# A change to a kernel

A Trainium2 kernel in Tile for eight cores. Each change is traced through the code before it is run; then its result is given, and at the end why.

## The inputs

From the reference program:

~~~python
kernel_name = 'mk_recurrent_d1_jaxref_r8_281d79'
~~~

The reference program's inputs, by name, type and shape, before any split over the cores:

~~~text
L0_attn_x: bfloat16 [16, 256, 128]
L0_attn_Wq: bfloat16 [128, 128]
L0_attn_Aq: bfloat16 [128, 8]
L0_attn_Bq: bfloat16 [8, 128]
L0_attn_Wk: bfloat16 [128, 128]
L0_attn_Ak: bfloat16 [128, 8]
L0_attn_Bk: bfloat16 [8, 128]
L0_attn_Wv: bfloat16 [128, 128]
L0_attn_Av: bfloat16 [128, 8]
L0_attn_Bv: bfloat16 [8, 128]
L0_attn_Wp: bfloat16 [128, 128]
L0_ffn_W1: bfloat16 [8, 128, 512]
L0_ffn_b1: bfloat16 [8, 512]
L0_ffn_W2: bfloat16 [8, 512, 128]
L0_ffn_b2: bfloat16 [8, 128]
L0_ffn_Wr: bfloat16 [128, 8]
L0_ffn_br: bfloat16 [8]
~~~

## The kernel

This version passes the check below. Lines that stand in the diff are not repeated here, as marked.

~~~python
import numpy as np
import ml_dtypes
import concourse.bass as bass
import concourse.tile as tile
# ... lines 5 to 25 stand in the diff
    psel = np.zeros((128, 512))
    for g in range(4):
        for r in range(4):
            for d in range(8):
# ... lines 30 to 59 stand in the diff
        tc.psum_pool(name="pa", bufs=2) as pa,
        tc.psum_pool(name="pf", bufs=2) as pf,
        tc.psum_pool(name="py", bufs=1) as py,
        tc.psum_pool(name="pm", bufs=1) as pm,
# ... lines 64 to 178 stand in the diff
        nc.tensor.matmul(prl[:, 4], ones[:], wr[:], start=True, stop=True)
# ... lines 180 to 199 stand in the diff
        for c in range(4):
            nc.tensor.matmul(
                pidx[:, c // 2, c % 2], _bc(idx[:, c : c + 1], 1, 128), ident, start=True, stop=True
            )
        idxb = s.tile([128, 2, 256], BF, name="idxb")
# ... lines 205 to 352 stand in the diff
                            inc += bin(get_dma_mask_from_physical(ph, phys0)).count("1")
                        cc.wait_entry_barrier(synchronizes=[every[:]])
                        cc.wait_inc(cc.sems[b], inc, acquire=[every[:]])
                    else:
# ... lines 357 to 363 stand in the diff
                            routing_id=pa0.rid,
                            dma_engine_mask=get_dma_mask_from_physical(me, phys0),
                        )
        nc.sync.dma_start(out=orow[:, 0:2], in_=res[:].rearrange("p b c d -> p b (c d)"))
        ev = every[:].rearrange("p r b f -> p (r b) f")
        nc.sync.dma_start(out=orow[:, 2:9], in_=ev[:, 0:7])
        nc.scalar.dma_start(out=orow[:, 9:16], in_=ev[:, 7:14])
~~~

## The check

Each version is built for the chip and then run in the instruction-level simulator with its race detector on. The run must end, and the outputs must be finite and agree with the reference within bounds. A version can fail by a data race, a semaphore race, a deadlock, NaN or inf, wrong values, a read of memory that it has not written, or a refusal by the build. The simulator fills memory that was never written with NaN and refuses most reads of bytes that still belong to an earlier tile. Tile gives a tile its slot at its first write; tiles of one tag take their slots in the order in which the code first writes them, while other ready work may be reordered; a deadlock over slots is found when the kernel is built.

## Change 1, to the kernel above

~~~diff
--- before.py
+++ after.py
@@ -5,21 +5,20 @@
 from concourse import mybir
 from concourse.libnrt import PhysicalAddress, get_dma_mask_from_physical, logical_to_physical_core_id
 BF = mybir.dt.bfloat16
+F16 = mybir.dt.float16
 F32 = mybir.dt.float32
-FR = mybir.dt.float32r
 ACTF = mybir.ActivationFunctionType
 OP = mybir.AluOpType
 AX = mybir.AxisListType
 NEG = -1.0e30
+MROW = 11
+MSC = 64.0
 def input_shard_spec():
     return {"L0_attn_x": (("core_a", "core_b", "hbm"), None, None)}
 def _bc(ap, axis, n):
     shape = list(ap.shape)
     shape[axis] = n
     return ap.broadcast_to(shape)
-def _round_bits(v, bits):
-    m, e = np.frexp(v)
-    return np.ldexp(np.round(m * 2.0**bits) / 2.0**bits, e)
 def _consts():
     ident = np.eye(128)
     mask = np.where(np.arange(128)[None, :] > np.arange(128)[:, None], NEG, 0.0)
@@ -30,30 +29,29 @@
                 psel[(4 * g + r) * 8 + d, g * 128 + 32 * r + d] = 1.0
     jt = np.zeros((128, 256))
     for p in range(128):
-        if p % 32 in (8, 9):
+        if p % 32 in (8, 9, 10):
             jt[p] = np.arange(256)
-    sel = np.zeros((128, 8))
-    for p in range(128):
-        if p % 32 < 8:
-            sel[p, p % 32] = 1.0
-    cb = np.concatenate([ident, mask, psel, jt, sel, mask.T], axis=1).astype(ml_dtypes.bfloat16)
+        if p % 32 == MROW:
+            jt[p] = MSC
     start = 2.0 ** (-(2.0 ** (-(4 - 3))))
     slopes = [np.float32(start * start**i) for i in range(16)]
     al = np.zeros((128, 4), np.float32)
     for g in range(4):
         for r in range(4):
-            s = float(slopes[4 * g + r])
-            hi = _round_bits(s, 11)
-            al[32 * r + 8, g] = -hi
-            al[32 * r + 9, g] = -(s - hi)
-    return cb, al
+            s = np.float32(slopes[4 * g + r])
+            for k in range(3):
+                part = np.float32(s.astype(ml_dtypes.bfloat16))
+                al[32 * r + 8 + k, g] = -part
+                s = np.float32(s - part)
+    rank = np.tile(8.0 - np.arange(8), (128, 1))
+    return np.concatenate([ident, mask, mask, mask.T, mask.T, psel, jt, al, rank], axis=1).astype(ml_dtypes.bfloat16)
 def kernel(tc, ins, outs):
     nc = tc.nc
     x_d = ins["L0_attn_x"]
     out = outs[0]
-    cb_np, al_np = _consts()
+    cb_np = _consts()
     cb_d = nc.inline_tensor(cb_np, name="cb")
-    al_d = nc.inline_tensor(al_np, name="al")
+    NCB = cb_np.shape[1]
     with (
         tc.sbuf_pool(name="s", bufs=1) as s,
         tc.sbuf_pool(name="w", bufs=2) as w,
@@ -64,115 +62,121 @@
     ):
         x = s.tile([128, 2, 2, 128], BF, name="x")
         nc.sync.dma_start(out=x[:], in_=x_d[:, :, :].rearrange("b (p c) d -> p b c d", c=2))
-        cb = s.tile([128, 1160], BF, name="cb")
+        cb = s.tile([128, NCB], BF, name="cb")
         nc.scalar.dma_start(out=cb[:], in_=cb_d[:, :])
-        wq = {}
-        eng = {"q": nc.sync, "k": nc.scalar, "v": nc.sync, "p": nc.scalar}
-        for n in "qkvp":
-            wq[n] = s.tile([128, 128], BF, name="w" + n)
-            eng[n].dma_start(out=wq[n][:], in_=ins["L0_attn_W" + n][:, :])
-        la, lb = {}, {}
-        for n in "qkv":
-            la[n] = s.tile([128, 8], BF, name="la" + n)
-            nc.gpsimd.dma_start(out=la[n][:], in_=ins["L0_attn_A" + n][:, :])
-            lb[n] = s.tile([8, 128], BF, name="lb" + n)
-            nc.gpsimd.dma_start(out=lb[n][:], in_=ins["L0_attn_B" + n][:, :])
-        al = s.tile([128, 4], F32, name="al")
-        nc.gpsimd.dma_start(out=al[:], in_=al_d[:, :])
+        la = s.tile([128, 3, 32], BF, name="la")
+        nc.vector.memset(la[:], 0.0)
+        wqkv = s.tile([128, 3, 128], BF, name="wqkv")
+        wp = s.tile([128, 128], BF, name="wp")
+        lb = s.tile([128, 128], BF, name="lb")
+        aeng = [nc.sync, nc.scalar, nc.gpsimd]
+        beng = [nc.sync, nc.scalar, nc.gpsimd]
+        for i, n in enumerate("qkv"):
+            aeng[i].dma_start(out=la[:, i, 0:8], in_=ins["L0_attn_A" + n][:, :])
+            beng[i].dma_start(out=lb[32 * i : 32 * i + 8, :], in_=ins["L0_attn_B" + n][:, :])
+            (nc.sync, nc.scalar, nc.sync)[i].dma_start(out=wqkv[:, i], in_=ins["L0_attn_W" + n][:, :])
         wr = s.tile([128, 8], BF, name="wr")
         nc.gpsimd.dma_start(out=wr[:], in_=ins["L0_ffn_Wr"][:, :])
         br = s.tile([128, 8], BF, name="br")
         nc.gpsimd.dma_start(out=br[:], in_=_bc(ins["L0_ffn_br"][:].unsqueeze(0), 0, 128))
         b1 = s.tile([8, 512], BF, name="b1")
-        nc.gpsimd.dma_start(out=b1[:], in_=ins["L0_ffn_b1"][:, :])
+        nc.sync.dma_start(out=b1[:], in_=ins["L0_ffn_b1"][:, :])
         b2 = s.tile([8, 128], BF, name="b2")
-        nc.gpsimd.dma_start(out=b2[:], in_=ins["L0_ffn_b2"][:, :])
+        nc.scalar.dma_start(out=b2[:], in_=ins["L0_ffn_b2"][:, :])
         w1 = s.tile([128, 8, 512], BF, name="w1")
         w2 = s.tile([128, 8, 4, 128], BF, name="w2")
         for h in range(2):
             es = slice(4 * h, 4 * h + 4)
             nc.sync.dma_start(out=w1[:, es], in_=ins["L0_ffn_W1"][es].rearrange("e d h -> d e h"))
             nc.sync.dma_start(out=w2[:, es], in_=ins["L0_ffn_W2"][es].rearrange("e (p c) d -> p e c d", c=4))
+        nc.sync.dma_start(out=wp[:], in_=ins["L0_attn_Wp"][:, :])
         ident = cb[:, 0:128]
-        maskb = cb[:, 128:256]
-        psel = cb[:, 256:768]
-        jt = cb[:, 768:1024]
-        sel = cb[:, 1024:1032]
-        maskbT = cb[:, 1032:1160]
-        every = s.tile([128, 7, 2, 256], BF, name="every")
-        nc.gpsimd.memset(every[:], 0.0)
-        ones = s.tile([128, 128], BF, name="ones")
-        nc.gpsimd.memset(ones[:], 1.0)
-        identr = s.tile([128, 128], FR, name="identr")
-        nc.vector.tensor_copy(identr[:], ident)
+        mask2 = cb[:, 128:384].rearrange("p (n c) -> p n c", c=128)
+        maskT2 = cb[:, 384:640].rearrange("p (n c) -> p n c", c=128)
+        psel = cb[:, 640:1152]
+        jt = cb[:, 1152:1408]
+        alb = cb[:, 1408:1412]
+        rank = cb[:, 1412:1420]
+        tiny = s.tile([128, 4], F32, name="tiny")
+        mhalf = s.tile([128, 4], F32, name="mhalf")
+        wz = s.tile([128, 512], BF, name="wz")
+        nc.vector.memset(tiny[:], 1.0)
+        nc.vector.memset(wz[:], 0.0)
+        nc.gpsimd.memset(mhalf[:], -0.5)
+        tiny2 = s.tile([128, 4], F32, name="tiny2")
+        nc.gpsimd.tensor_tensor(tiny2[:], tiny[:], mhalf[:], OP.pow)
+        tiny3 = s.tile([128, 4], F32, name="tiny3")
+        nc.scalar.activation(tiny3[:], tiny[:], ACTF.Exp)
+        pz = py.tile([128, 512], F32, name="pz", tag="y")
+        for _ in range(8):
+            nc.tensor.matmul(pz[:], wz[:, 0:128], wz[:], start=True, stop=True)
+        al = s.tile([128, 4], F32, name="al")
+        nc.vector.tensor_copy(al[:], alb)
         st = s.tile([128, 4, 6], F32, name="st")
         mv = s.tile([128, 4, 2], F32, name="mv")
         rstd = s.tile([128, 4], F32, name="rstd")
-        xn = s.tile([128, 4, 128], FR, name="xn")
+        xn = s.tile([128, 4, 128], F16, name="xn")
         xc = x[:].rearrange("p b c d -> p (b c) d")
         for c in range(4):
             nc.vector.bn_stats(st[:, c], xc[:, c])
         for c in range(4):
             nc.vector.bn_aggr(mv[:, c], st[:, c])
         ve = s.tile([128, 4], F32, name="ve")
-        mhalf = s.tile([128, 4], F32, name="mhalf")
-        nc.gpsimd.memset(mhalf[:], -0.5)
         nc.vector.tensor_scalar(ve[:], mv[:, :, 1], 1e-5, None, OP.add)
         nc.gpsimd.tensor_tensor(rstd[:], ve[:], mhalf[:], OP.pow)
         for c in range(4):
             nc.vector.tensor_scalar(xn[:, c], xc[:, c], mv[:, c, 0:1], rstd[:, c : c + 1], OP.subtract, OP.mult)
         xT = s.tile([128, 4, 128], BF, name="xT")
-        pt = pm.tile([128, 4, 128], BF, name="pt", tag="m")
+        pt = pf.tile([128, 4, 128], BF, name="pt", tag="f")
         for c in range(4):
             nc.tensor.transpose(pt[:, c], xc[:, c], ident)
         nc.scalar.copy(xT[:], pt[:])
-        xnT = s.tile([128, 2, 256], FR, name="xnT")
-        xnTb = s.tile([128, 2, 256], BF, name="xnTb")
-        pt = pm.tile([128, 2, 2, 128], F32, name="pt", tag="m")
-        for c in range(4):
-            nc.tensor.matmul(pt[:, c // 2, c % 2], xn[:, c], identr[:], start=True, stop=True)
-        for b in range(2):
-            nc.scalar.copy(xnT[:, b].rearrange("d (p c) -> d p c", c=2), pt[:, b].rearrange("d c p -> d p c"))
-        nc.vector.tensor_copy(xnTb[:], xnT[:])
-        wT = {}
-        for n in "qkv":
-            cols = 128 if n == "v" else 512
-            rhs = ident if n == "v" else psel
-            ps = pf.tile([8, 512], F32, name="pla", tag="f")
-            nc.tensor.matmul(ps[:, :cols], la[n][:], rhs, start=True, stop=True)
-            lat = w.tile([8, 512], BF, name="lat")
-            nc.vector.tensor_scalar(lat[:, :cols], ps[:, :cols], 2.0, None, OP.mult)
-            ps = pf.tile([128, 512], F32, name="pw", tag="f")
-            nc.tensor.matmul(ps[:, :cols], wq[n][:], rhs, start=True, stop=False)
-            nc.tensor.matmul(ps[:, :cols], lb[n][:], lat[:, :cols], start=False, stop=True)
-            wT[n] = s.tile([128, cols], FR, name="wT" + n)
-            nc.scalar.activation(wT[n][:], ps[:, :cols], ACTF.Copy, scale=(1.0 / np.sqrt(8.0) if n == "q" else 1.0))
-        wpT = s.tile([128, 128], BF, name="wpT")
-        ps = pf.tile([128, 128], BF, name="pwp", tag="f")
-        nc.tensor.transpose(ps[:], wq["p"][:], ident)
-        nc.vector.tensor_scalar(wpT[:], ps[:], 0.5, None, OP.mult)
+        aT = s.tile([96, 128], BF, name="aT")
+        ps = pf.tile([96, 128], BF, name="paT", tag="f")
+        nc.tensor.transpose(ps[:], la[:].rearrange("p n r -> p (n r)"), ident)
+        nc.scalar.activation(aT[:], ps[:], ACTF.Copy, scale=2.0)
+        ps = pm.tile([128, 3, 128], F32, name="pab", tag="m")
+        for i in range(3):
+            nc.tensor.matmul(ps[:, i], aT[32 * i : 32 * i + 8, :], lb[32 * i : 32 * i + 8, :], start=True, stop=True)
+        we = s.tile([128, 3, 128], F16, name="we")
+        nc.vector.tensor_tensor(we[:], ps[:], wqkv[:], OP.add)
+        xnT = s.tile([128, 2, 256], F16, name="xnT")
+        ptn = pm.tile([128, 2, 2, 128], F32, name="ptn", tag="m")
+        for c in range(4):
+            nc.tensor.matmul(ptn[:, c // 2, c % 2], xn[:, c], ident, start=True, stop=True)
+        pw = pa.tile([128, 2, 512], F32, name="pw", tag="a")
+        nc.tensor.matmul(pw[:, 0], we[:, 0], psel, start=True, stop=True)
+        nc.tensor.matmul(pw[:, 1], we[:, 1], psel, start=True, stop=True)
+        pwv = pf.tile([128, 128], F32, name="pwv", tag="f")
+        nc.tensor.matmul(pwv[:], we[:, 2], ident, start=True, stop=True)
+        wqT = s.tile([128, 512], F16, name="wqT")
+        wkT = s.tile([128, 512], F16, name="wkT")
+        wvT = s.tile([128, 128], F16, name="wvT")
+        nc.scalar.activation(wqT[:], pw[:, 0], ACTF.Copy, scale=1.0 / np.sqrt(8.0))
+        nc.scalar.copy(wkT[:], pw[:, 1])
+        nc.scalar.copy(wvT[:], pwv[:])
+        nc.scalar.copy(xnT[:, 0].rearrange("d (p c) -> d p c", c=2), ptn[:, 0].rearrange("d c p -> d p c"))
+        nc.vector.tensor_copy(xnT[:, 1].rearrange("d (p c) -> d p c", c=2), ptn[:, 1].rearrange("d c p -> d p c"))
         xnT2 = xnT[:].rearrange("d b t -> d (b t)")
         qT, kT = [], []
         for g in range(4):
-            ps = pf.tile([128, 512], F32, name="pq", tag="f")
-            nc.tensor.matmul(ps[:], wT["q"][:, g * 128 : g * 128 + 128], xnT2, start=True, stop=True)
-            qg = s.tile([128, 2, 256], FR, name=f"qT{g}")
-            nc.scalar.activation(qg[:].rearrange("p b t -> p (b t)"), ps[:], ACTF.Identity, bias=al[:, g : g + 1])
+            ps = pa.tile([128, 2, 512], F32, name="pqk", tag="a")
+            nc.tensor.matmul(ps[:, 0], wqT[:, g * 128 : g * 128 + 128], xnT2, start=True, stop=True)
+            nc.tensor.matmul(ps[:, 1], wkT[:, g * 128 : g * 128 + 128], xnT2, start=True, stop=True)
+            qg = s.tile([128, 2, 256], F16, name=f"qT{g}")
+            nc.scalar.activation(qg[:].rearrange("p b t -> p (b t)"), ps[:, 0], ACTF.Identity, bias=al[:, g : g + 1])
+            kg = s.tile([128, 2, 256], F16, name=f"kT{g}")
+            nc.vector.tensor_tensor(
+                kg[:], ps[:, 1].rearrange("p (b t) -> p b t", b=2), _bc(jt.unsqueeze(1), 1, 2), OP.add
+            )
             qT.append(qg)
-            ps = pf.tile([128, 512], F32, name="pk", tag="f")
-            nc.tensor.matmul(ps[:], wT["k"][:, g * 128 : g * 128 + 128], xnT2, start=True, stop=True)
-            kg = s.tile([128, 2, 256], FR, name=f"kT{g}")
-            nc.vector.tensor_tensor(
-                kg[:], ps[:].rearrange("p (b t) -> p b t", b=2), _bc(jt.unsqueeze(1), 1, 2), OP.add
-            )
             kT.append(kg)
-        v1 = s.tile([128, 4, 16, 9], BF, name="v1")
-        nc.gpsimd.memset(v1[:], 1.0)
-        ps = pm.tile([128, 4, 128], F32, name="pv", tag="m")
-        for c in range(4):
-            nc.tensor.matmul(ps[:, c], xnT2[:, c * 128 : c * 128 + 128], wT["v"][:], start=True, stop=True)
-        for c in range(4):
-            nc.scalar.copy(v1[:, c, :, 0:8], ps[:, c].rearrange("p (h d) -> p h d", d=8))
+        ones = s.tile([128, 128], BF, name="ones")
+        nc.gpsimd.memset(ones[:], 1.0)
+        nm = [s.tile([128, 2, 4, 32], BF, name=f"nm{b}") for b in range(2)]
+        mT = [s.tile([128, 2, 128], F16, name=f"mT{i}") for i in range(4)]
+        for b in range(2):
+            nc.gpsimd.memset(nm[b][:], 0.0)
         prl = pm.tile([128, 5, 8], F32, name="prl", tag="m")
         for c in range(4):
             nc.tensor.matmul(prl[:, c], xT[:, c], wr[:], start=True, stop=True)
@@ -180,20 +184,15 @@
         lg = s.tile([128, 5, 8], F32, name="lg")
         nc.vector.tensor_copy(lg[:], prl[:])
         lgc = s.tile([128, 4, 8], F32, name="lgc")
-        for c in range(4):
-            nc.vector.scalar_tensor_tensor(lgc[:, c], lg[:, 4], mv[:, c, 0:1], lg[:, c], OP.mult, OP.subtract)
-        nrs = s.tile([128, 4], F32, name="nrs")
-        nc.vector.tensor_scalar(nrs[:], rstd[:], -1.0, None, OP.mult)
-        for c in range(4):
-            nc.vector.scalar_tensor_tensor(lgc[:, c], lgc[:, c], nrs[:, c : c + 1], br[:], OP.mult, OP.add)
+        nc.vector.tensor_tensor(lgc[:], _bc(mv[:, :, 0:1], 2, 8), _bc(lg[:, 4:5], 1, 4), OP.mult)
+        nc.vector.tensor_tensor(lgc[:], lg[:, 0:4], lgc[:], OP.subtract)
+        nc.vector.tensor_tensor(lgc[:], lgc[:], _bc(rstd[:].unsqueeze(2), 2, 8), OP.mult)
+        nc.vector.tensor_tensor(lgc[:], lgc[:], _bc(br[:].unsqueeze(1), 1, 4), OP.add)
         lmx = s.tile([128, 4], F32, name="lmx")
         nc.vector.tensor_reduce(lmx[:], lgc[:], axis=AX.X, op=OP.max)
         eqm = s.tile([128, 4, 8], F32, name="eqm")
         nc.vector.tensor_tensor(eqm[:], lgc[:], _bc(lmx[:].unsqueeze(2), 2, 8), OP.is_equal)
-        rank = s.tile([128, 8], F32, name="rank")
-        for e in range(8):
-            nc.gpsimd.memset(rank[:, e : e + 1], float(8 - e))
-        nc.vector.tensor_tensor(eqm[:], eqm[:], _bc(rank[:].unsqueeze(1), 1, 4), OP.mult)
+        nc.vector.tensor_tensor(eqm[:], eqm[:], _bc(rank.unsqueeze(1), 1, 4), OP.mult)
         idx = s.tile([128, 4], BF, name="idx")
         nc.vector.tensor_reduce(idx[:], eqm[:], axis=AX.X, op=OP.max)
         pidx = pm.tile([128, 2, 2, 128], F32, name="pidx", tag="m")
@@ -205,148 +204,193 @@
         for b in range(2):
             nc.scalar.copy(idxb[:, b].rearrange("d (p c) -> d p c", c=2), pidx[:, b].rearrange("d c p -> d p c"))
         b1T = s.tile([128, 4, 8], F32, name="b1T")
-        ps = pm.tile([128, 4, 8], F32, name="pb1", tag="m")
-        b1v = b1[:].rearrange("e (p c) -> e p c", c=4)
-        for c in range(4):
-            nc.tensor.matmul(ps[:, c], b1v[:, :, c], ident[0:8, 0:8], start=True, stop=True)
-        nc.vector.tensor_copy(b1T[:], ps[:])
         xm = s.tile([128, 8, 512], BF, name="xm")
-        xnTb2 = xnTb[:].rearrange("d b t -> d (b t)")
         idxb2 = idxb[:].rearrange("d b t -> d (b t)")
-        for e in range(8):
+        def ffn_bias():
+            ps = pf.tile([128, 4, 8], F32, name="pb1", tag="f")
+            b1v = b1[:].rearrange("e (p c) -> e p c", c=4)
+            for c in range(4):
+                nc.tensor.matmul(ps[:, c], b1v[:, :, c], ident[0:8, 0:8], start=True, stop=True)
+            nc.scalar.copy(b1T[:], ps[:])
+        def ffn_mask(e):
             mk = w.tile([128, 512], BF, name="mk")
             nc.vector.tensor_scalar(mk[:], idxb2, float(8 - e), None, OP.is_equal)
-            nc.gpsimd.tensor_tensor(xm[:, e], mk[:], xnTb2, OP.mult)
+            nc.gpsimd.tensor_tensor(xm[:, e], mk[:], xnT2, OP.mult)
+        v1 = s.tile([128, 4, 16, 9], F16, name="v1")
+        nc.gpsimd.memset(v1[:], 1.0)
+        def vproj():
+            ps = pm.tile([128, 4, 128], F32, name="pv", tag="m")
+            for c in range(4):
+                nc.tensor.matmul(ps[:, c], xnT2[:, c * 128 : c * 128 + 128], wvT[:], start=True, stop=True)
+            nc.scalar.copy(v1[:, :, :, 0:8], ps[:].rearrange("p c (h d) -> p c h d", d=8))
+        wpT = s.tile([128, 128], BF, name="wpT")
+        def wp_prep():
+            ps = pf.tile([128, 128], BF, name="pwp", tag="f")
+            nc.tensor.transpose(ps[:], wp[:], ident)
+            nc.scalar.activation(wpT[:], ps[:], ACTF.Copy, scale=0.5)
         yT = py.tile([128, 512], F32, name="yT", tag="y")
-        state = {"n": 0}
-        def ffn(e):
+        hq = []
+        def ffn_up(n):
+            e, c = divmod(n, 4)
             w1v = w1[:, e].rearrange("d (p c) -> d p c", c=4)
-            for c in range(4):
-                ps = pf.tile([128, 512], F32, name="ph", tag="f")
-                nc.tensor.matmul(ps[:], w1v[:, :, c], xm[:, e], start=True, stop=True)
-                h = w.tile([128, 512], BF, name="h", bufs=4)
-                if e < 6:
-                    nc.scalar.activation(h[:], ps[:], ACTF.Relu, bias=b1T[:, c, e : e + 1])
-                else:
-                    nc.vector.tensor_scalar(h[:], ps[:], b1T[:, c, e : e + 1], 0.0, OP.add, OP.max)
-                nc.tensor.matmul(yT[:], w2[:, e, c], h[:], start=(e == 0 and c == 0), stop=False)
-            if e == 7:
+            ps = pf.tile([128, 512], F32, name="ph", tag="f")
+            nc.tensor.matmul(ps[:], w1v[:, :, c], xm[:, e], start=True, stop=True)
+            h = w.tile([128, 512], BF, name="h", bufs=4)
+            if n % 5 < 3:
+                nc.scalar.activation(h[:], ps[:], ACTF.Relu, bias=b1T[:, c, e : e + 1])
+            else:
+                nc.vector.tensor_scalar(h[:], ps[:], b1T[:, c, e : e + 1], 0.0, OP.add, OP.max)
+            hq.append((e, c, h))
+        def ffn_down():
+            e, c, h = hq.pop(0)
+            nc.tensor.matmul(yT[:], w2[:, e, c], h[:], start=(e == 0 and c == 0), stop=False)
+            if e == 7 and c == 3:
                 ob = _bc(ones[0:8, 0:1], 1, 512)
                 nc.tensor.matmul(yT[:], b2[:], ob, start=False, stop=True)
-        nm = [s.tile([128, 4, 32], BF, name=f"nm{b}") for b in range(2)]
-        mT = [s.tile([128, 128], BF, name=f"mT{b}") for b in range(2)]
-        for b in range(2):
-            nc.gpsimd.memset(nm[b][:], 0.0)
-        def pass1(b, g):
-            m3 = mx[b]
-            for rr in range(2):
-                S = pa.tile([128, 2, 512], F32, name="S", tag="a")
-                for k in range(2):
-                    r = 2 * rr + k
-                    q = qT[g][32 * r : 32 * r + 10, b]
-                    kk = kT[g][32 * r : 32 * r + 10, b]
-                    nc.tensor.matmul(S[:, k, 0:128], q[:, 0:128], kk[:, 0:128], start=True, stop=False, skip_group_check=True)
-                    nc.tensor.matmul(S[:, k, 128:384], q[:, 128:256], kk[:, 0:256], start=False, stop=False, skip_group_check=True)
-                for k in range(2):
-                    nc.tensor.matmul(S[:, k, 0:128], ident, maskb, start=False, stop=False, skip_group_check=True)
-                    nc.tensor.matmul(S[:, k, 256:384], ident, maskb, start=False, stop=True, skip_group_check=True)
-                nc.vector.tensor_reduce(
-                    m3[:, g, 2 * rr : 2 * rr + 2, :],
-                    S[:, :, 0:384].rearrange("p k (n c) -> p k n c", c=128),
-                    axis=AX.X,
-                    op=OP.max,
+        mx = [s.tile([128, 4, 4, 3], F32, name=f"mx{b}") for b in range(2)]
+        def rows(n):
+            b, g, rr = n // 8, (n // 2) % 4, n % 2
+            return b, g, rr
+        def pass1(n):
+            b, g, rr = rows(n)
+            S = pa.tile([128, 2, 512], F32, name="S", tag="a")
+            for k in range(2):
+                r = 2 * rr + k
+                q = qT[g][32 * r : 32 * r + MROW, b]
+                kk = kT[g][32 * r : 32 * r + MROW, b]
+                nc.tensor.matmul(S[:, k, 0:128], q[:, 0:128], kk[:, 0:128], start=True, stop=False, skip_group_check=True)
+                nc.tensor.matmul(S[:, k, 128:384], q[:, 128:256], kk[:, 0:256], start=True, stop=False, skip_group_check=True)
+            for k in range(2):
+                dg = S[:, k].rearrange("p (n c) -> p n c", c=128)[:, 0:4:2][:, 0:2]
+                nc.tensor.matmul(dg, ident, mask2, start=False, stop=True, skip_group_check=True)
+            nc.vector.tensor_reduce(
+                mx[b][:, g, 2 * rr : 2 * rr + 2, :],
+                S[:, :, 0:384].rearrange("p k (n c) -> p k n c", c=128),
+                axis=AX.X,
+                op=OP.max,
+            )
+        def fold(b, hf):
+            i = 2 * b + hf
+            gs = slice(2 * hf, 2 * hf + 2)
+            nmv = nm[b][:, :, :, gs].rearrange("p q r g -> p q g r")
+            nc.vector.tensor_copy(nmv[:, 0], mx[b][:, gs, :, 0])
+            nc.vector.tensor_tensor(nmv[:, 1], mx[b][:, gs, :, 1], mx[b][:, gs, :, 2], OP.max)
+            ps = pf.tile([128, 2, 128], BF, name="pmT", tag="f")
+            for q in range(2):
+                nc.tensor.transpose(ps[:, q], nm[b][:, q].rearrange("p r i -> p (r i)"), ident)
+            nc.scalar.activation(mT[i][:], ps[:], ACTF.Copy, scale=-1.0 / MSC)
+            for g in range(2 * hf, 2 * hf + 2):
+                nc.sync.dma_start(
+                    out=qT[g][MROW : MROW + 97 : 32, b], in_=mT[i][g : g + 97 : 32].rearrange("p q t -> p (q t)")
                 )
-        mx = [s.tile([128, 4, 4, 3], F32, name=f"mx{b}") for b in range(2)]
-        def fold(b):
-            nmv = nm[b][:, :, 0:8].rearrange("p r (g q) -> p g r q", q=2)
-            nc.vector.tensor_scalar(nmv[:, :, :, 0], mx[b][:, :, :, 0], -1.0, None, OP.mult)
-            m1 = w.tile([128, 4, 4], F32, name="m1")
-            nc.vector.tensor_tensor(m1[:], mx[b][:, :, :, 1], mx[b][:, :, :, 2], OP.max)
-            nc.vector.tensor_scalar(nmv[:, :, :, 1], m1[:], -1.0, None, OP.mult)
-            ps = pm.tile([128, 128], BF, name="pmT", tag="m")
-            nc.tensor.transpose(ps[:], nm[b][:].rearrange("p r i -> p (r i)"), ident)
-            nc.vector.tensor_copy(mT[b][:], ps[:])
         o = s.tile([128, 2, 2, 128], BF, name="o")
         oT = s.tile([128, 2, 256], BF, name="oT")
-        def pass2(b):
-            po = pm.tile([128, 2, 16, 9], F32, name="po", tag="m")
-            for g in range(4):
-                for rr in range(2):
-                    S = pa.tile([128, 2, 512], F32, name="S", tag="a")
-                    for k in range(2):
-                        r = 2 * rr + k
-                        q = qT[g][32 * r : 32 * r + 10, b]
-                        kk = kT[g][32 * r : 32 * r + 10, b]
-                        nc.tensor.matmul(S[:, k, 0:256], kk[:, 0:128], q[:, 0:256], start=True, stop=False, skip_group_check=True)
-                        nc.tensor.matmul(S[:, k, 256:384], kk[:, 128:256], q[:, 128:256], start=False, stop=False, skip_group_check=True)
-                        for blk, qb in ((0, 0), (1, 1), (2, 1)):
-                            sl = _bc(sel[32 * r : 32 * r + 8, 2 * g + qb : 2 * g + qb + 1], 1, 128)
-                            nc.tensor.matmul(
-                                S[:, k, blk * 128 : blk * 128 + 128],
-                                sl,
-                                mT[b][32 * r : 32 * r + 8, :],
-                                start=False,
-                                stop=False,
-                                skip_group_check=True,
-                            )
-                    for k in range(2):
-                        nc.tensor.matmul(S[:, k, 0:128], ident, maskbT, start=False, stop=False, skip_group_check=True)
-                        nc.tensor.matmul(S[:, k, 256:384], ident, maskbT, start=False, stop=True, skip_group_check=True)
-                    P = w.tile([128, 2, 384], BF, name="P", bufs=3)
-                    nc.scalar.activation(P[:], S[:, :, 0:384], ACTF.Exp)
-                    for k in range(2):
-                        hh = 4 * g + 2 * rr + k
-                        nc.tensor.matmul(po[:, 0, hh], P[:, k, 0:128], v1[:, 2 * b, hh], start=True, stop=True, skip_group_check=True)
-                        nc.tensor.matmul(po[:, 1, hh], P[:, k, 128:256], v1[:, 2 * b, hh], start=True, stop=False, skip_group_check=True)
-                        nc.tensor.matmul(po[:, 1, hh], P[:, k, 256:384], v1[:, 2 * b + 1, hh], start=False, stop=True, skip_group_check=True)
+        pend = {}
+        po = {}
+        def pass2(n):
+            b, g, rr = rows(n)
+            S = pa.tile([128, 2, 512], F32, name="S", tag="a")
+            for k in range(2):
+                r = 2 * rr + k
+                q = qT[g][32 * r : 32 * r + MROW + 1, b]
+                kk = kT[g][32 * r : 32 * r + MROW + 1, b]
+                nc.tensor.matmul(S[:, k, 0:256], kk[:, 0:128], q[:, 0:256], start=True, stop=False, skip_group_check=True)
+                nc.tensor.matmul(S[:, k, 256:384], kk[:, 128:256], q[:, 128:256], start=True, stop=False, skip_group_check=True)
+            for k in range(2):
+                dg = S[:, k].rearrange("p (n c) -> p n c", c=128)[:, 0:4:2][:, 0:2]
+                nc.tensor.matmul(dg, ident, maskT2, start=False, stop=True, skip_group_check=True)
+            P = w.tile([128, 2, 384], F16, name="P", bufs=3)
+            nc.scalar.activation(P[:], S[:, :, 0:384], ACTF.Exp)
+            pend[n] = P
+        def pv(n):
+            b, g, rr = rows(n)
+            P = pend.pop(n)
+            if n % 8 == 0:
+                po[b] = pm.tile([128, 2, 16, 9], F32, name="po", tag="m")
+            p = po[b]
+            for k in range(2):
+                hh = 4 * g + 2 * rr + k
+                nc.tensor.matmul(p[:, 0, hh], P[:, k, 0:128], v1[:, 2 * b, hh], start=True, stop=True, skip_group_check=True)
+                nc.tensor.matmul(p[:, 1, hh], P[:, k, 128:256], v1[:, 2 * b, hh], start=True, stop=False, skip_group_check=True)
+                nc.tensor.matmul(p[:, 1, hh], P[:, k, 256:384], v1[:, 2 * b + 1, hh], start=False, stop=True, skip_group_check=True)
+        def norm(b):
+            p = po[b]
             rc = w.tile([128, 2, 16], F32, name="rc")
-            nc.vector.reciprocal(rc[:], po[:, :, :, 8])
+            nc.vector.reciprocal(rc[:], p[:, :, :, 8])
             nc.vector.tensor_tensor(
-                o[:, b].rearrange("p q (h d) -> p q h d", d=8), po[:, :, :, 0:8], _bc(rc[:].unsqueeze(3), 3, 8), OP.mult
+                o[:, b].rearrange("p q (h d) -> p q h d", d=8), p[:, :, :, 0:8], _bc(rc[:].unsqueeze(3), 3, 8), OP.mult
             )
             pt = pf.tile([128, 2, 128], BF, name="poT", tag="f")
             for qb in range(2):
                 nc.tensor.transpose(pt[:, qb], o[:, b, qb], ident)
             nc.vector.tensor_copy(oT[:, b], pt[:].rearrange("d q t -> d (q t)"))
-        for b in range(2):
-            for g in range(4):
-                pass1(b, g)
-            fold(b)
-        for e in range(8):
-            ffn(e)
         th = s.tile([128, 512], F32, name="th")
         gT = s.tile([128, 2, 256], BF, name="gT")
-        nc.scalar.activation(th[:], yT[:], ACTF.Tanh, scale=0.5)
-        nc.vector.scalar_tensor_tensor(gT[:].rearrange("d b t -> d (b t)"), th[:], 1.0, yT[:], OP.add, OP.mult)
         gt = s.tile([128, 2, 2, 128], BF, name="gt")
-        pt = pf.tile([128, 2, 2, 128], BF, name="pgt", tag="f")
-        for b in range(2):
-            gv = gT[:, b].rearrange("d (p c) -> d p c", c=2)
-            for c in range(2):
-                nc.tensor.transpose(pt[:, b, c], gv[:, :, c], ident)
-        nc.vector.tensor_copy(gt[:], pt[:])
+        def gate():
+            nc.scalar.activation(th[:], yT[:], ACTF.Tanh, scale=0.5)
+            nc.vector.scalar_tensor_tensor(gT[:].rearrange("d b t -> d (b t)"), th[:], 1.0, yT[:], OP.add, OP.mult)
+            pt = pf.tile([128, 2, 2, 128], BF, name="pgt", tag="f")
+            for b in range(2):
+                gv = gT[:, b].rearrange("d (p c) -> d p c", c=2)
+                for c in range(2):
+                    nc.tensor.transpose(pt[:, b, c], gv[:, :, c], ident)
+            nc.vector.tensor_copy(gt[:], pt[:])
         res = s.tile([128, 2, 2, 128], BF, name="res")
         orow = out[:, :, :].rearrange("b (p c) d -> p b (c d)", c=2)
         def final(b):
-            ps = pm.tile([128, 2, 128], F32, name="pao", tag="m")
+            ps = pf.tile([128, 2, 128], F32, name="pao", tag="f")
             ov = oT[:, b].rearrange("d (p c) -> d p c", c=2)
             for c in range(2):
                 nc.tensor.matmul(ps[:, c], ov[:, :, c], wpT[:], start=True, stop=True)
             t = w.tile([128, 2, 128], F32, name="t")
             nc.vector.tensor_tensor(t[:], ps[:], gt[:, b], OP.mult)
             nc.vector.tensor_tensor(res[:, b], t[:], x[:, b], OP.add)
+        every = s.tile([128, 7, 2, 256], BF, name="every")
+        SK = 6
+        nf = 0
+        ffn_bias()
+        for e in range(8):
+            ffn_mask(e)
+        for i in range(16 + SK + 1):
+            if i < 16:
+                pass1(i)
+            if SK <= i < 16 + SK:
+                pass2(i - SK)
+            if i == 0:
+                vproj()
+            for _ in range(2):
+                if nf < 32 and i >= 1:
+                    ffn_up(nf)
+                    nf += 1
+                    if len(hq) > 2:
+                        ffn_down()
+            if nf == 32:
+                while hq:
+                    ffn_down()
+            if i - SK - 1 >= 0:
+                pv(i - SK - 1)
+            if i < 16 and i % 4 == 3:
+                fold(i // 8, (i // 4) % 2)
+            if i == 2:
+                wp_prep()
+            if i == 3:
+                nc.gpsimd.memset(every[:], 0.0)
+            if i == SK + 8:
+                norm(0)
+            if i == 18:
+                gate()
+                final(0)
+        norm(1)
+        final(1)
         groups = [list(range(8))]
-        pass2(0)
-        final(0)
-        pass2(1)
-        final(1)
         with tc.collective(replica_groups=groups, shared_outs=[every[:]], sems=2) as cc:
             for b in range(2):
                 for arm in tc.SwitchCoreId([mybir.EngineType.Pool], n=256):
                     base = arm.logical - arm.logical % 8
-                    rank = arm.logical % 8
+                    rank_ = arm.logical % 8
                     phys0 = logical_to_physical_core_id(base, arm.node_id_4) % 128
-                    if rank == 0:
+                    if rank_ == 0:
                         inc = 0
                         for r in range(1, 8):
                             ph = logical_to_physical_core_id(base + r, arm.node_id_4) % 128
@@ -357,7 +401,7 @@
                         me = int(arm) % 128
                         pa0 = PhysicalAddress.from_phys(phys0)
                         cc.remote_dma(
-                            every[:, rank - 1, b],
+                            every[:, rank_ - 1, b],
                             res[:, b].rearrange("p c d -> p (c d)"),
                             remote_sem=cc.sems[b],
                             pid=pa0.pnc,
~~~

### Trace

1. The hunks, in order.
 - Constants: `F16`, `MROW = 11`, `MSC = 64.0`; `jt` gains row 10 and row 11 (value 64); `sel` goes; slopes become three bf16 parts; `al` and `rank` move into `cb`; the masks are doubled.
 - Loads: `la` [128,3,32] zeroed then filled, `wqkv`, `lb` (rows 32i..32i+8), `wp` late.
 - Warm-up: `tiny`, `wz`, and `pz` in tag y.
 - Projections: `xn`, `xnT`, q, k and v become float16; `aT`, `pab` (tag m), `we`, `pw` and `pqk` (tag a).
 - Router: broadcast `tensor_tensor` ops replace the loops.
 - FFN: split into `ffn_up`/`ffn_down` with `hq`.
 - Attention: `pass1(n)`, `fold(b, hf)`, `pass2(n)`, `pv(n)`; the max travels by DMA into `qT` row 11; `start` flags change on S.
 - Schedule: one loop of 23 trips with SK = 6. In the collective `rank` becomes `rank_`.

2. Constant widths: 128 + 256 + 256 = 640, psel to 1152, jt to 1408, al to 1412, rank to 1420. The slices `cb[:, 640:1152]`, `cb[:, 1408:1412]` and `cb[:, 1412:1420]` match. The parts of al sit on rows 8, 9 and 10 of each quadrant, where jt holds the position. Row 11 has al = 0 and jt = 64. Closed.

3. Unwritten bytes of `lb`? Only rows 32i..32i+8 are loaded, and only `lb[32 * i : 32 * i + 8, :]` is read. `la` is zeroed by `nc.vector.memset(la[:], 0.0)` before its DMAs, so the transpose over 96 columns reads written bytes. `every` is still zeroed, at `if i == 3`, before its outputs and the collective. `rank` in the collective would have shadowed the constant; it is renamed in all three places. Closed.

4. Algebra of `we`: aT rows 32i..32i+8 hold 2·Aᵀ; the K = 8 matmul against lb gives [out, in], added to W. Multiplying as stationary with psel gives [in, 512], as the old `wT` did. The vector add takes one PSUM input and one SBUF input, which is legal. float16 stationary with bfloat16 moving (`we`, `psel`; `xn`, `ident`) is new; the Trainium skill does not say whether such a mix is refused.

5. `pab`: three matmuls write `ps[:, i]` with operands at partitions 0, 32 and 64. The tile is 3·128·4 = 1536 bytes, one bank. Are these different row tiles in one bank? Yes: K = 8 at partition 32i is row tile 32i. The Trainium skill's PSUM page states that different row tiles may not access one bank at the same time and that software must keep them apart. Tile orders two TensorE instructions only by queue. On hardware this is a real hazard; whether the race detector models two TensorE writes against each other is not shown by the printed lines. It stays open as a possible failure.

6. PSUM slots: pa is 2 × 2 banks, pf 2, py 1, pm 1, eight in all. Tag y: `pz` is never read and is free after its eight matmuls, before yT. Tag m in first-write order: pab, ptn, prl, pidx, pv, po[0], po[1]. pv is filled at i = 0, po[0] first at i = 7 (`pv(0)`), po[1] at i = 15. `norm(0)` runs at i = 14, after `pv(7)` in that trip, so po[0] is released before po[1]. Closed.

7. FFN counts: two `ffn_up` per trip from i = 1 reach 32 at i = 16, where `while hq` drains. hq holds at most 3 and h has 4 slots. `gate()` at i = 18 reads yT complete. wpT is made at i = 2. Closed.

8. Max path: `fold` comes at i = 3, 7, 11 and 15, covering n = 0..3, 4..7, 8..11 and 12..15. pass2 of n = 0, 4, 8, 12 comes at i = 6, 10, 14, 18, each later. The DMA writes `qT[g][MROW : MROW + 97 : 32, b]`, rows 11, 43, 75, 107, from mT rows g, 32+g, 64+g, 96+g, which are nm's (r, i) order. The scale -1/64 against jt's 64 gives -max. pass1 reads 11 rows, pass2 12. The partition step lies in dim 0, and both sides have four partitions. Closed.

9. Router: (lg − mean·lg4)·rstd + br equals the removed form with its two negations. Closed.

10. The `start` flags. pass1 now has, per k, `S[:, k, 0:128], ... start=True`, then `S[:, k, 128:384], ... start=True`, then `matmul(dg, ident, mask2, start=False, ...)`. The old second matmul had start=False. S is [128, 2, 512] float32, so each `S[:, k]` is exactly one 2 KiB bank. What does the second start clear? The Trainium skill's PSUM page says a first matmul clears the written bits over the whole bank on the quadrants written, not just its output. Trace for k = 0:
 - matmul 1: bits of columns 0..127 set, data = scores.
 - matmul 2: all bank bits cleared, then 128..383 set. Columns 0..127 keep their data with clear bits.
 - dg covers blocks n = 0 and n = 2, columns 0..127 and 256..383. On 256..383 the bit is set and the mask is added. On 0..127 the bit is clear and the mask overwrites the scores.
 
 All of one k's matmuls reach all 128 output partitions, so every quadrant is affected.

11. Could the check's model clear only the output's own columns? The passing kernel argues against it: its second matmul, `S[:, k, 128:384] ... start=False`, relied on the first one's start to clear columns 128..383, since pa has two slots and earlier S tiles left those bits set. With output-only clearing it would have added stale scores. So bank-wide clearing fits the passing version, unless a new tile resets the bits by itself.

12. pass2 repeats it: `S[:, k, 0:256]` start=True, `S[:, k, 256:384]` start=True, then dg with maskT2 on 0..127 and 256..383. Columns 0..127 (keys 0..127 by queries 0..127) become just 0 or -1e30. Exp gives 1 or 0. Columns 128..255 keep their data, as dg does not touch them.

13. Consequence: for both batches and all 16 heads, queries 0..127 get a uniform causal average, with no q·k and no ALiBi slope (the first slope is about 0.707). The ones column of v1 counts the same weights, so the division is finite: no NaN, no inf. The values of half the rows are wrong. pass1's max for block 0 becomes 0, harmless by itself as it is overwritten too.

14. pv: `p[:, 1, hh]` start=True is followed at once by its start=False partner in program order, and no other start falls between them. Closed.

15. Ranking: the overwritten diagonal block of steps 10 to 13 happens on every schedule, since TensorE matmuls run in program order. The row-tile sharing of `pab` is earlier, but only possible as a reported conflict. The residual x could hide part of the error if the weights are small. The forecast is finite wrong values.

Verdict before the run: it gives wrong values (chance of passing: 14 in 100).

### Result

The version failed with a data race.

~~~text
concourse.bass_interp.WorkerRaceCondition: Worker process crashed during simulation: 1 (exit code 1), 2 (exit code 1), 3 (exit code 1), 4 (exit code 1), 5 (exit code 1), 6 (exit code 1), 7 (exit code 1), 8 (exit code 1)
Worker 1 raised bass_rust.PsumBankConflict: PSUM bank conflict (core 0): PE WRITE(pab_196) and the earlier PE WRITE(pab_196) both use PSUM bank 7, partitions 0-31, and nothing orders them: the earlier instruction is PE instruction #28 and engine PE is only synchronized with PE instructions through #26. PSUM collision: two Tensor Engine matmuls from different row tiles (stationary operands at SBUF partitions 0 and 32, tiling mode 32x128) write the same PSUM bank quadrant (partitions 0-127 and 0-127) without ordering. The PE array runs different row tiles of one tiling mode concurrently; on trn2 [cut]
Prior Instruction I-197 :  PE Matmult wait:S[DMAHW3_88]>=16 out=[dt.float32@pab_196_set:[[384, 128], [1, 128]]] in=[dt.bfloat16@lb_120_set:[[128, 8], [1, 128]], dt.bfloat16@aT_192_set:[[128, 8], [1, 128]]] start_tensor_calc=True stop_tensor_calc=True tile_size=(32, 128) tile_position=(0, 0) ldweights=False  update:S[PE_88]++1 layer=timed_kernel
Current Instruction I-198 :  PE Matmult wait:S[DMAHW6_88]>=16 out=[dt.float32@pab_196_set+128:[[384, 128], [1, 128]]] in=[dt.bfloat16@lb_120_set+4096:[[128, 8], [1, 128]], dt.bfloat16@aT_192_set+4096:[[128, 8], [1, 128]]] start_tensor_calc=True stop_tensor_calc=True tile_size=(32, 128) tile_position=(32, 0) ldweights=False  update:S[PE_88]++1 layer=timed_kernel
Prior Instruction Traceback:
File "kernel.py", line 140, in kernel
nc.tensor.matmul(ps[:, i], aT[32 * i : 32 * i + 8, :], lb[32 * i : 32 * i + 8, :], start=True, stop=True)
~~~

## Trying a fix

Step 5 holds: I-197 and I-198 write pab's bank 7 from row tiles 0 and 32, unordered; i = 2 would follow from 64. All three products need one row tile. The start slip of steps 10 and 12, same bank in pass1 and pass2, is mended too.

~~~diff
--- before.py
+++ after.py
@@ -69,10 +69,10 @@
         wqkv = s.tile([128, 3, 128], BF, name="wqkv")
         wp = s.tile([128, 128], BF, name="wp")
-        lb = s.tile([128, 128], BF, name="lb")
+        lb = s.tile([8, 3, 128], BF, name="lb")
         aeng = [nc.sync, nc.scalar, nc.gpsimd]
         beng = [nc.sync, nc.scalar, nc.gpsimd]
         for i, n in enumerate("qkv"):
             aeng[i].dma_start(out=la[:, i, 0:8], in_=ins["L0_attn_A" + n][:, :])
-            beng[i].dma_start(out=lb[32 * i : 32 * i + 8, :], in_=ins["L0_attn_B" + n][:, :])
+            beng[i].dma_start(out=lb[:, i], in_=ins["L0_attn_B" + n][:, :])
             (nc.sync, nc.scalar, nc.sync)[i].dma_start(out=wqkv[:, i], in_=ins["L0_attn_W" + n][:, :])
         wr = s.tile([128, 8], BF, name="wr")
@@ -132,11 +132,12 @@
             nc.tensor.transpose(pt[:, c], xc[:, c], ident)
         nc.scalar.copy(xT[:], pt[:])
-        aT = s.tile([96, 128], BF, name="aT")
-        ps = pf.tile([96, 128], BF, name="paT", tag="f")
-        nc.tensor.transpose(ps[:], la[:].rearrange("p n r -> p (n r)"), ident)
+        aT = s.tile([8, 3, 128], BF, name="aT")
+        ps = pf.tile([8, 3, 128], BF, name="paT", tag="f")
+        for i in range(3):
+            nc.tensor.transpose(ps[:, i], la[:, i, 0:8], ident)
         nc.scalar.activation(aT[:], ps[:], ACTF.Copy, scale=2.0)
         ps = pm.tile([128, 3, 128], F32, name="pab", tag="m")
         for i in range(3):
-            nc.tensor.matmul(ps[:, i], aT[32 * i : 32 * i + 8, :], lb[32 * i : 32 * i + 8, :], start=True, stop=True)
+            nc.tensor.matmul(ps[:, i], aT[:, i], lb[:, i], start=True, stop=True)
         we = s.tile([128, 3, 128], F16, name="we")
         nc.vector.tensor_tensor(we[:], ps[:], wqkv[:], OP.add)
@@ -260,5 +261,5 @@
                 kk = kT[g][32 * r : 32 * r + MROW, b]
                 nc.tensor.matmul(S[:, k, 0:128], q[:, 0:128], kk[:, 0:128], start=True, stop=False, skip_group_check=True)
-                nc.tensor.matmul(S[:, k, 128:384], q[:, 128:256], kk[:, 0:256], start=True, stop=False, skip_group_check=True)
+                nc.tensor.matmul(S[:, k, 128:384], q[:, 128:256], kk[:, 0:256], start=False, stop=False, skip_group_check=True)
             for k in range(2):
                 dg = S[:, k].rearrange("p (n c) -> p n c", c=128)[:, 0:4:2][:, 0:2]
@@ -296,5 +297,5 @@
                 kk = kT[g][32 * r : 32 * r + MROW + 1, b]
                 nc.tensor.matmul(S[:, k, 0:256], kk[:, 0:128], q[:, 0:256], start=True, stop=False, skip_group_check=True)
-                nc.tensor.matmul(S[:, k, 256:384], kk[:, 128:256], q[:, 128:256], start=True, stop=False, skip_group_check=True)
+                nc.tensor.matmul(S[:, k, 256:384], kk[:, 128:256], q[:, 128:256], start=False, stop=False, skip_group_check=True)
             for k in range(2):
                 dg = S[:, k].rearrange("p (n c) -> p n c", c=128)[:, 0:4:2][:, 0:2]
~~~

With aT and lb both at partitions 0-7, the three pab matmuls share row tile 0, where queue order is enough. Every S bank again gets one start, so dg adds the mask to the scores. lb and aT take 768 bytes per partition each, against 256 before, and paT stays within one bank. The remaining risk is the float16 projections against unknown bounds, or a later fault that the early stop hid. Chance of passing: 82 in 100.

The patched version passed the check.

The pass confirms that no unordered row-tile pair is left in `pab`; it was not run on a chip. The patch cures the fault and gives up the single 96-column transpose and the products' separate row tiles. "All three products need one row tile" is too strong: a bank for each row tile would also do. Zeroing `la` is now superfluous. No run tested the `start` hunks alone, so they are not proven.

## Why change 1 failed

The message and the Trainium skill's PSUM page give the rule: different row tiles may not write one bank at the same time, and software must order them. Tile leaves two TensorE instructions to queue order.

Before the change each `lb[n]` was its own tile of 8 partitions, so these K = 8 matmuls used one row tile.

A chip is exposed too: the PSUM page measured error 1004 for two row tiles writing one bank and quadrant at four or more fp32 columns, and these write 128.

The trace in hindsight. Step 5 had the cause, then ranked it only possible, because the printed lines did not show that the checker models two TensorE writes. The check names a race detector, and Tile leaves exactly this pair unguarded, as step 5 itself said. No wait between the three matmuls appears in the loop, so the hazard deserved first place, being met before attention.

Step 15 instead ranked the second `start=True` in `pass1` and `pass2` first. Steps 10 and 12 follow the PSUM page's bank-wide clearing soundly, but the run stopped earlier, so the wrong values were never seen. The patched version has `start=False` at both places.

Step 6's bank sum says nothing about which row tiles write a bank.

To carry over. When several small-K matmuls take operands at different 32-partition starts and write one PSUM tile, work out the bank of each output. Then give each row tile its own bank, bring the operands to one row tile, or make each later matmul wait for the earlier one to complete, since Tile leaves TensorE pairs to queue order. Rank such a pair above a later value fault.
